# A change to a kernel

A Trainium2 kernel in raw Bass. Each change is traced through the code before it is run; then its result is given, and at the end why.

## The inputs

From the reference program:

~~~python
kernel_name = 'mk_seq_postln_d1_jaxref_r4_d4c86f'
_drawn_inputs = setup_inputs
def setup_inputs(seed: int=0):
    np.random.seed(seed)
    _w = jnp.asarray
    def _L0_attn_setup():
        import jax, jax.numpy as jnp
        import numpy as np
        B, T, D = (2, 512, 1024)
        H = 32
        HKV = 1
        HD = D // H
        key = jax.random.key(seed)
        ks = jax.random.split(key, 9)
        s = lambda fan_in: 1.0 / np.sqrt(fan_in)
        return {'x': jax.random.normal(ks[0], (B, T, D), dtype=jnp.float32), 'wq_w': jax.random.normal(ks[1], (H * HD, D), dtype=jnp.float32) * s(D), 'wq_b': jax.random.normal(ks[2], (H * HD,), dtype=jnp.float32) * 0.02, 'wk_w': jax.random.normal(ks[3], (HKV * HD, D), dtype=jnp.float32) * s(D), 'wk_b': jax.random.normal(ks[4], (HKV * HD,), dtype=jnp.float32) * 0.02, 'wv_w': jax.random.normal(ks[5], (HKV * HD, D), dtype=jnp.float32) * s(D), 'wv_b': jax.random.normal(ks[6], (HKV * HD,), dtype=jnp.float32) * 0.02, 'wo_w': jax.random.normal(ks[7], (D, H * HD), dtype=jnp.float32) * s(H * HD), 'wo_b': jax.random.normal(ks[8], (D,), dtype=jnp.float32) * 0.02}
    _L0_attn_in = _L0_attn_setup()
    def _L0_ffn_setup():
        import jax, jax.numpy as jnp
        import numpy as np
        FP8_MAX = 448.0
        EPS = 1e-12
        key = jax.random.key(seed)
        kx, kw = jax.random.split(key)
        x = jax.random.normal(kx, (8, 512, 1024), dtype=jnp.float32)
        weight = jax.random.normal(kw, (1024, 1024), dtype=jnp.float32) * 0.02
        return {'x': x, 'weight': weight}
    _L0_ffn_in = _L0_ffn_setup()
    _d = {'L0_attn_x': _L0_attn_in['x'], 'L0_attn_wq_w': _L0_attn_in['wq_w'], 'L0_attn_wq_b': _L0_attn_in['wq_b'], 'L0_attn_wk_w': _L0_attn_in['wk_w'], 'L0_attn_wk_b': _L0_attn_in['wk_b'], 'L0_attn_wv_w': _L0_attn_in['wv_w'], 'L0_attn_wv_b': _L0_attn_in['wv_b'], 'L0_attn_wo_w': _L0_attn_in['wo_w'], 'L0_attn_wo_b': _L0_attn_in['wo_b'], 'L0_ffn_weight': _L0_ffn_in['weight']}
    _x0 = _d['L0_attn_x']
    _d['L0_attn_x'] = jax.random.normal(jax.random.fold_in(jax.random.key(seed), 1), (2, 2048, 1024), dtype=_x0.dtype)
    del _x0
    return _d
def setup_inputs(seed=0):
    import zlib
    import numpy as np
    out = dict(_drawn_inputs(seed))
    spreads = {}
    factors = {'L0_attn_wq_b': 31.818, 'L0_attn_wk_b': 64.0, 'L0_attn_wo_b': 3.015}
    for name, (base, spread) in spreads.items():
        noise = np.random.default_rng([zlib.crc32(name.encode()), seed]).standard_normal(out[name].shape)
        drawn = base * np.exp(spread * noise) if base else spread * noise
        out[name] = jnp.asarray(drawn.astype(out[name].dtype))
    for name, factor in factors.items():
        out[name] = (out[name] * factor).astype(out[name].dtype)
    return out
~~~

## The kernel

This version passes the check below. Parts that the changes do not touch are left out, as marked.

~~~python
from contextlib import ExitStack
import concourse.bass as bass
from concourse import mybir
F32 = mybir.dt.float32
F32R = mybir.dt.float32r
BF16 = mybir.dt.bfloat16
I32 = mybir.dt.int32
ALU = mybir.AluOpType
ACT = mybir.ActivationFunctionType
AX = mybir.AxisListType
RMAX = bass.bass_isa.ReduceOp.max
P = 128
FP8_MAX = 448.0
# ... lines 14 to 17 left out
def build(nc, x_t, x, w_qkv, b_qkv, w_o, b_o, w_f, out, B, T, H):
    D = x.shape[1]
    HD = D // H
    KT = D // P
    NB = 512
    TB = B * T // NB
    JB = T // NB
    QT = NB // P
    TT = T // P
    TILES = B * TT
    HG = P // HD
    G = H // HG
    MT = G + 1
    NH = D // 512
    SR = 3 * HD
    SM = SR + 2
    SCALE = float(HD) ** -0.5
    SAFE_NORMS = (EXP_SAFE / SCALE) ** 2
    SLOTS = QT
    REPS = HD // HG
    FIXED = 4 + HG
    LN = 7
    LN2 = 6
    assert KT == B * G // 2
# ... lines 42 to 49 stand in the diff
    x_tiles = x.rearrange("(n p) d -> n p d", p=P)
    out_tiles = out.rearrange("(n p) d -> n p d", p=P)
    ctx = ExitStack()
    def sem(name):
        return ctx.enter_context(nc.semaphore(name))
    with ctx:
# ... lines 56 to 68 stand in the diff
            xt_raw = sb("xt_raw", [P, KT, NB], F32, s)
            xt_hi = sb("xt_hi", [P, 2, KT, NB], F32R, s)
            xt_lo0 = sb("xt_lo0", [P, KT, NB], F32R, s)
            with ExitStack() as s_stage:
                w_stage = sb("w_stage", [P, 2, KT, P], F32, s_stage)
# ... lines 74 to 91 stand in the diff
        with ExitStack() as s:
            wo_hi = sb("wo_hi", [P, KT, D], F32R, s)
# ... lines 94 to 110 stand in the diff
                end_res = sb("end_res", [P, QT, D], F32, s_end)
# ... lines 112 to 125 stand in the diff
            wf_lo = sb("wf_lo", [P, KT, D], F32R, s)
            s.enter_context(nc.sbuf_tensor("res_place", [P, D], F32))
            wf = sb("wf", [P, KT, D], F32, s)
            x1 = sb("x1", [P, 4, D], F32, s)
            x_sim = sb("x_sim", [P, 2, D], F32, s)
            xs_hi = sb("xs_hi", [P, 2, KT, P], F32R, s)
            xs_lo = sb("xs_lo", [P, 2, KT, P], F32R, s)
            y2 = sb("y2", [P, 2, D], F32, s)
            stats2 = sb("stats2", [P, 2, NH, 6], F32, s)
            moments2 = sb("moments2", [P, 2, 4], F32, s)
        bank = ctx.enter_context(nc.psum_tensor("bank", [P, 8, 512], F32))
        Y_BANK, DEN_BANK, KV_BANK = 7, 6, 6
# ... lines 138 to 147 left out
        qkv_done = sem("qkv_done")
        raw_ready = sem("raw_ready")
        sq_ready = sem("sq_ready")
        norm_done = sem("norm_done")
        norm_read = sem("norm_read")
        hi_cut = sem("hi_cut")
        lo_cut = sem("lo_cut")
# ... lines 155 to 161 stand in the diff
        k_sq = sem("k_sq")
# ... lines 163 to 174 stand in the diff
        m_turned = sem("m_turned")
        m_hi_cut, m_lo_cut = sem("m_hi_cut"), sem("m_lo_cut")
        m_sent = sem("m_sent")
        attend_go = sem("attend_go")
        wo_in = [sem(f"wo_in{i}") for i in range(4)]
# ... lines 180 to 186 stand in the diff
        masked = sem("masked")
        pv_done = sem("pv_done")
        acc_done = sem("acc_done")
        den_done = sem("den_done")
        den_read = sem("den_read")
        spread_done = sem("spread_done")
# ... lines 193 to 199 left out
        end_in = [sem(f"end_in{t}") for t in range(QT)]
        res_ready = sem("res_ready")
        ln1 = sem("ln1")
        x1_sent = sem("x1_sent")
        end_sent = sem("end_sent")
        piece_in = sem("piece_in")
        piece_clip = sem("piece_clip")
        piece_sent = sem("piece_sent")
# ... lines 208 to 221 left out
        SEQ_GROUPS = JB * G
        def key_tiles(j):
            return QT * (j + 1)
        def group(b, j, gp, r):
            return b * SEQ_GROUPS + (j * G + r) + gp * 2
# ... lines 227 to 229 left out
        def projected(b, j, gp):
            return b * TT + (j - 1) * QT + gp
        def stored_alone(b, j, gp):
            return b * (TT - QT) + (j - 1) * QT + gp
        def first_query(j, t):
            return P * max(0, t - QT * j)
        def pairs_of_groups(eng, b, body):
            for j in range(JB):
                first, last = int(j == 0), int(j == JB - 1)
# ... lines 239 to 250 left out
        def wait_apart(eng, semaphore, value):
            eng.wait_ge(semaphore, value)
            eng.sem_inc(passed, 1)
        def one(ap):
            return ap.rearrange("p a n -> p (a n)")
# ... lines 256 to 259 left out
        def _(sp):
# ... lines 261 to 266 left out
            for half in range(2):
                k = slice(half * KT // 2, (half + 1) * KT // 2)
                sp.dma_start(xt_raw[:, k], x_t[0, :, k]).then_inc(xt_in, 16)
                sp.wait_ge(xt_in, 16 * (half + 1))
            for m in range(1, MT):
                load_w(m)
            sp.dma_start(wf_tile[:], w_f[:, 0]).then_inc(wf_tile_in, 16)
            with sp.Fori(1, TB) as tb:
                for half in range(2):
                    k = slice(half * KT // 2, (half + 1) * KT // 2)
                    sp.wait_ge(xt_cut, tb * 2 + (half + 1))
                    sp.dma_start(xt_raw[:, k], x_t[bass.ds(tb, 1), :, k].rearrange("a p k n -> p (a k) n")).then_inc(xt_in, 16)
                    wait_apart(sp, xt_in, tb * 32 + 16 * (half + 1))
                sp.wait_ge(wf_tile_read, tb + 1)
                sp.dma_start(wf_tile[:], one(w_f[:, bass.ds(tb, 1)])).then_inc(wf_tile_in, 16)
# ... lines 282 to 290 stand in the diff
            sp.sem_inc(project_over, 1)
            needed = sp.value_load(flag[0:1, 0:1], min_val=0, max_val=1)
# ... lines 293 to 302 stand in the diff
                            head = bass.ds(hp * 2 + r, 1)
                            sp.wait_ge(m_turned, n + 1)
                            for rows, src in ((0, q_hi_m), (HD, q_lo_m), (2 * HD, q_hi_m)):
                                sp.dma_start(q_m[rows:rows + HD, r].bitcast(F32).rearrange("p (t n) -> p t n", n=NB),
# ... lines 307 to 345 stand in the diff
                pairs_of_groups(sp, b, body)
                for t in range(QT):
                    tile = projected(b, JB, t)
                    if t == 0:
# ... lines 350 to 356 stand in the diff
            sp.wait_ge(x1_sent, 16 * (TILES - B * QT + 1))
            for r in range(4):
                sp.dma_start(x1[:, r], x1_d[r]).then_inc(x1_in[r], 16)
            sp.wait_ge(end_sent, 16 * QT * (B + 1))
            with sp.Fori(1, TILES // 4) as i:
                for r in range(4):
                    sp.wait_ge(f_read, i * 4 + r + 1)
                    sp.dma_start(x1[:, r], x1_d[bass.ds(i * 4 + r, 1)].rearrange("a p d -> p (a d)")).then_inc(x1_in[r], 16)
# ... lines 365 to 367 left out
        def _(pool):
            pool.sem_inc(xt_cut, 2)
            nc.gpsimd.memset(ident[:], 0.0).then_inc(consts, 1)
            nc.gpsimd.memset(mask_bf[:], 0.0).then_inc(consts, 1)
# ... lines 372 to 375 left out
            nc.gpsimd.affine_select(out=ident[:], in_=ident[:], compare_op=ALU.not_equal, fill=1.0,
                                    base=0, pattern=[[-1, P]], channel_multiplier=1).then_inc(consts, 1)
            nc.gpsimd.affine_select(out=mask_bf[:], in_=mask_bf[:], compare_op=ALU.is_ge, fill=MASKED,
                                    base=0, pattern=[[-1, P]], channel_multiplier=1).then_inc(consts, 1)
            for h in range(HG):
                pool.wait_ge(consts, 7 + h)
# ... lines 382 to 387 stand in the diff
                wait_apart(pool, done, before + (NH + 2))
                nc.gpsimd.tensor_tensor(moments[:, 2:3], moments[:, 1:2], exponent[:], ALU.pow).then_inc(done, 1)
            def cut_x(i, r):
                tb = i * 2 + r
                wait_apart(pool, qkv_done, tb * MT + MT)
                if r == 1:
                    pool.wait_ge(w_cut, MT)
                for half in range(2):
                    k = slice(half * KT // 2, (half + 1) * KT // 2)
# ... lines 397 to 400 left out
                    nc.gpsimd.tensor_tensor(xt_lo[r][:, k], xt_raw[:, k], xt_hi[:, r, k].bitcast(F32), ALU.subtract).then_inc(xt_cut, 1)
            cut_x(0, 1)
            with pool.Fori(1, TB // 2) as i:
                for r in range(2):
                    cut_x(i, r)
# ... lines 406 to 428 stand in the diff
                    if j > 0:
                        tile = projected(b, j, gp)
                        wait_apart(pool, att_hi_cut, tile + 1)
                        heads = att[:, (j - 1) % 2 * G:(j - 1) % 2 * G + G, bass.ds(gp * P, P)]
                        nc.gpsimd.tensor_tensor(att_lo[:], heads, att_hi[:].bitcast(F32), ALU.subtract).then_inc(att_cut, 1)
                    for r in range(2):
                        n, s0 = group(b, j, gp, r), step(b, j, gp, r)
                        for i in range(QT):
                            t = QT * j + i
                            off = first_query(j, t)
                            wait_apart(pool, p_done, s0 * 2 + (2 * t + 4))
                            tri = prob[:, t % SLOTS, :, off:off + P]
                            nc.gpsimd.affine_select(out=tri, in_=tri, compare_op=ALU.is_ge, fill=0.0, base=0,
                                                    pattern=[[0, HG], [1, P]], channel_multiplier=-1).then_inc(masked, 1)
                        if j > 0 and r == 0:
                            pool.wait_ge(res_in, stored_alone(b, j, gp) * 16 + 16)
                            nc.gpsimd.tensor_tensor(res[:], res[:], bo[:], ALU.add).then_inc(res_ready, 1)
# ... lines 446 to 448 left out
                for t in range(QT):
                    tile = projected(b, JB, t)
                    pool.wait_ge(att_hi_cut, tile + 1)
                    heads = att[:, (JB - 1) % 2 * G:(JB - 1) % 2 * G + G, t * P:(t + 1) * P]
# ... lines 453 to 480 left out
        def _(act):
# ... lines 482 to 499 left out
            def send(tb, m):
                act.wait_ge(lo_cut, tb * G + (m + 3))
                rows = slice(m * P, (m + 1) * P)
                act.dma_start(q_hi_d[bass.ds(tb, 1), rows].rearrange("a p n -> p (a n)"), part_hi[:, m % 2].bitcast(F32)).then_inc(part_sent[m % 2], 16)
                act.dma_start(q_lo_d[bass.ds(tb, 1), rows].rearrange("a p n -> p (a n)"), part_lo[:, m % 2].bitcast(F32)).then_inc(part_sent[m % 2], 16)
            def add_bias(tb, m, at):
                act.wait_ge(qkv_done, tb * MT + (at + 1 + 2 * MT))
                if m == G:
                    nc.scalar.activation(one(kv[:, bass.ds(tb, 1)]), bank[:, KV_BANK], ACT.Identity, bias=bias[:, m:m + 1]).then_inc(raw_ready, 1)
                else:
                    u = tb * G + m
                    act.wait_ge(lo_cut, u + 1)
                    nc.scalar.activation(raw[:, m % 2], bank[:, m % 2], ACT.Identity, bias=bias[:, m:m + 1]).then_inc(raw_ready, 1)
                    act.wait_ge(norm_done, u + 1)
                    nc.scalar.activation(sq[:, m % 2], bank[:, m % 2], ACT.Square, bias=bias[:, m:m + 1]).then_inc(sq_ready, 1)
            with act.Fori(0, TB - 1) as tb:
                for m in range(MT):
                    add_bias(tb, m, m)
                    if m >= 1:
                        send(tb, m - 1)
            def square_keys(tb):
                act.wait_ge(centred, tb // JB + 1)
# ... lines 522 to 532 stand in the diff
                if m >= 1:
                    send(TB - 1, m - 1)
# ... lines 535 to 547 stand in the diff
            act.wait_ge(qkv_done, (TB + 2) * MT)
            act.dma_start(bo[:], b_o).then_inc(bo_in, 16)
            for k in range(4):
                upper_wo(k)
            for k in range(4, KT):
                act.wait_ge(wo_cut, k - 3)
# ... lines 554 to 558 left out
            with act.If(needed == 1):
                act.sem_inc(m_sent, 32 * JB)
                with act.Fori(0, B) as b:
                    with act.Fori(0, H) as h:
                        act.wait_ge(m_lo_cut, b * H + h + 2)
                        for c, part in ((0, max_hi), (1, max_lo)):
                            for j in range(JB):
                                act.dma_start(max_d[c].rearrange("t h (q p) -> (t h) q p", p=P)[bass.ds(b * (JB * H) + j * H + h, 1)].rearrange("a q p -> (a q) p"),
                                              part[j * QT:(j + 1) * QT].bitcast(F32)).then_inc(m_sent, 16)
            with act.Fori(0, B) as b:
                act.wait_ge(end_sent, b * (16 * QT) + 16 * QT)
                act.wait_ge(ln1, b * (TT * LN) + LN)
                def body(j, gp, first, last):
                    for r in range(2):
                        s0 = step(b, j, gp, r)
                        for t in range(key_tiles(j)):
                            off = first_query(j, t)
                            act.wait_ge(pv_done, s0 + (t + 1))
                            act.wait_ge(acc_done, s0 + (t + 1))
                            for p in range(2):
                                act.wait_ge(s_done, s0 * 2 + (2 * t + p + 2))
                                nc.scalar.activation(prob[:, t % SLOTS, 2 * p:2 * p + 2, off:NB], bank[:, 2 * p:2 * p + 2, off:NB],
                                                     ACT.Exp, scale=SCALE).then_inc(p_done, 1)
                            if t == 1 and not (first and r == 0):
                                act.wait_ge(pv_done, s0 + SLOTS)
                                nc.scalar.activation(group_before(j, gp, r), bank[:, 4 + (1 - r)], ACT.Copy).then_inc(pv_moved, 1)
                            if j > 0 and r == 0 and t == key_tiles(j) // 2 - 1:
# ... lines 586 to 591 stand in the diff
                nc.scalar.activation(att[:, (JB - 1) % 2 * G + G - 1], bank[:, 5], ACT.Copy).then_inc(pv_moved, 1)
                def end_store(t):
                    tile = projected(b, JB, t)
                    act.wait_ge(ln1, tile * LN + (LN + 6))
                    act.dma_start(x1_d[bass.ds(tile, 1)].rearrange("a p d -> p (a d)"), end_res[:, t]).then_inc(end_sent, 16)
                for t in range(QT):
                    act.wait_ge(att_ready, b * SEQ_GROUPS + (SEQ_GROUPS + 2))
                    act.wait_ge(y_done, projected(b, JB, t) * 2 + 2)
                    heads = att[:, (JB - 1) % 2 * G:(JB - 1) % 2 * G + G, t * P:(t + 1) * P]
                    nc.scalar.activation(end_hi[:, t % 2], heads, ACT.Copy).then_inc(att_hi_cut, 1)
                    if t >= 2:
                        end_store(t - 2)
                end_store(QT - 2)
                end_store(QT - 1)
# ... lines 606 to 609 left out
            def upper(r, n):
                act.wait_ge(t_done, n + 3)
                act.wait_ge(f_done, n + 1)
                nc.scalar.activation(xs_hi[:, r % 2].rearrange("p k n -> p (k n)"),
                                     bank[:, 2 * (r % 2):2 * (r % 2) + 2].rearrange("p k n -> p (k n)"), ACT.Copy).then_inc(t_hi, 1)
# ... lines 615 to 628 left out
        def _(dve):
# ... lines 630 to 661 left out
            def cut_queries(tb, m, at):
# ... lines 663 to 667 left out
                nc.vector.tensor_tensor(part_lo[:, m % 2], raw[:, m % 2], part_hi[:, m % 2].bitcast(F32), ALU.subtract).then_inc(lo_cut, 1)
                if m >= 1:
                    norm(tb, m - 1)
                if m == 1:
                    dve.wait_ge(wf_tile_in, tb * 16 + 16)
                    nc.vector.tensor_reduce(amax_w[:, bass.ds(tb, 1)], wf_tile[:], AX.X, ALU.max, apply_absolute_value=True).then_inc(wf_tile_read, 1)
            def sum_keys(tb, at):
                dve.wait_ge(raw_ready, tb * MT + (at + 3))
                nc.vector.reduce_sum(centre_part[0:SR, bass.ds(tb, 1)], one(kv[0:SR, bass.ds(tb, 1)]), AX.X).then_inc(k_summed, 1)
            with dve.Fori(0, TB - 1) as tb:
# ... lines 678 to 681 left out
            def centre_keys(b):
                keys = kv[0:SR, b * JB:(b + 1) * JB]
                dve.wait_ge(k_summed, TB + 2 * b)
                nc.vector.reduce_sum(centre[0:SR, b:b + 1], centre_part[0:SR, b * JB:(b + 1) * JB], AX.X).then_inc(k_summed, 1)
                dve.wait_ge(k_summed, TB + 2 * b + 1)
                nc.vector.tensor_scalar(centre[0:SR, b:b + 1], centre[0:SR, b:b + 1], 1.0 / T, None, ALU.mult).then_inc(k_summed, 1)
                dve.wait_ge(k_summed, TB + 2 * b + 2)
# ... lines 689 to 696 stand in the diff
            sum_keys(TB - 1, 0)
            for m in range(G):
                cut_queries(TB - 1, m, m + 1)
                if m < 2:
                    centre_keys(m)
                if m == 2:
                    dve.wait_ge(v_turned, 1)
                    nc.vector.tensor_copy(v_t[:].rearrange("p t q d -> p (t q d)"), bank[:, 4:6].rearrange("p a n -> p (a n)")).then_inc(v_copied, 1)
# ... lines 705 to 712 left out
            nc.vector.memset(small[:, 0:3], 0.0).then_inc(bound_steps, 1)
            dve.wait_ge(bound_steps, 1)
            nc.vector.tensor_reduce(small[:, 0:1], norms[:, :, 0:G], AX.XY, ALU.max).then_inc(bound_steps, 1)
            nc.vector.tensor_reduce(small[0:HD, 1:2], one(norms[0:HD, :, G:MT]), AX.X, ALU.max).then_inc(bound_steps, 1)
            nc.vector.tensor_reduce(small[:, 2:3], amax_w[:], AX.X, ALU.max).then_inc(bound_steps, 1)
# ... lines 718 to 763 left out
            with dve.Fori(0, B) as b:
                def body(j, gp, first, last):
                    for r in range(2):
                        n, s0 = group(b, j, gp, r), step(b, j, gp, r)
                        NT = key_tiles(j)
                        dve.wait_ge(den_done, n + 1)
                        for t in range(NT):
                            off = first_query(j, t)
                            if t >= 1:
                                dve.wait_ge(p_done, s0 * 2 + (2 * t + 4))
                                if t >= QT * j:
                                    dve.wait_ge(masked, n * QT + (t - QT * j + 1))
                                new = prob[:, t % SLOTS, :, off:NB]
                                if t == 1:
                                    if off > 0:
                                        nc.vector.tensor_copy(acc[:, r, :, 0:off], prob[:, 0, :, 0:off])
                                    nc.vector.tensor_tensor(acc[:, r, :, off:NB], prob[:, 0, :, off:NB], new, ALU.add).then_inc(acc_done, 2)
                                else:
                                    dve.wait_ge(acc_done, s0 + (t + SLOTS))
                                    nc.vector.tensor_tensor(acc[:, r, :, off:NB], acc[:, r, :, off:NB], new, ALU.add).then_inc(acc_done, 1)
                            if t == 2 and not (first and r == 0):
                                invert(n - 1)
                            if t == 3 and not (first and r == 0):
                                normalise_group(n - 1, group_before(j, gp, r))
# ... lines 788 to 796 stand in the diff
                                    add_residual(res[:], tile, 0, Y_BANK)
                                if r == 1 and t == min(NT // 2 + 4, NT - 1):
                                    add_residual(res[:], tile, 1, Y_BANK)
                                    dve.wait_ge(y_read, tile * 2 + 4)
                                    moments_of(res[:], stats[:, 0], moments[:, 0], ln1, tile * LN + LN)
                                if r == 1 and t == NT - 1:
                                    normalise(res[:], moments[:, 0], ln1, tile * LN + LN)
                                    largest(res[:], tile)
                pairs_of_groups(dve, b, body)
                invert(b * SEQ_GROUPS + (SEQ_GROUPS - 1))
                normalise_group(b * SEQ_GROUPS + (SEQ_GROUPS - 1), att[:, (JB - 1) % 2 * G + G - 1])
                def end_normalise(t):
                    tile = projected(b, JB, t)
                    normalise(end_res[:, t], moments[:, t % 2], ln1, tile * LN + LN)
# ... lines 811 to 871 left out
        def _(pe):
# ... lines 873 to 886 left out
            def project(tb, r, m):
# ... lines 888 to 892 left out
                dst = bank[:, m % 2 if m < G else KV_BANK]
                for k in range(KT):
                    if k % (KT // 2) == 0:
                        pe.wait_ge(xt_cut, tb * 2 + (2 + k // (KT // 2) + 1))
                    for a, c in THREE:
                        last = nc.tensor.matmul(dst, (w_hi, w_lo)[a][:, m, k], (xt_hi[:, r], xt_lo[r])[c][:, k],
# ... lines 899 to 909 left out
            def turn_values():
                pe.wait_ge(raw_ready, (TB - 1) * MT + 3)
                for tt in range(TILES):
                    tb, q = tt // QT, tt % QT
                    last = nc.tensor.transpose(bank[:, 4 + tt // (TILES // 2), tt % (TILES // 2) * HD:(tt % (TILES // 2) + 1) * HD],
                                               kv[SR:P, tb, q * P:(q + 1) * P], ident[SR:P, SR:P])
                last.then_inc(v_turned, 1)
            def key_norm(tb):
# ... lines 918 to 920 left out
                nc.tensor.matmul(bank[:, 6 + tb % 2], head_sum[0:HD, :], k_square[0:HD, tb % 2], start=True, stop=True).then_inc(k_norm_done, 1)
# ... lines 922 to 931 left out
            norm(TB - 1, G - 1)
            pe.wait_ge(flag_ready, 1)
            needed = pe.value_load(flag[0:1, 0:1], min_val=0, max_val=1)
# ... lines 935 to 941 stand in the diff
                            pe.wait_ge(m_q_in[r], b * (48 * H // 2) + hp * 48 + 48)
                            for q in range(TT):
                                pe.wait_ge(m_s_read, n * TT + (q + 1))
                                if q == 0:
                                    pe.wait_ge(m_lo_cut, n + 1)
                                queries = q_m[:, r, q * P:(q + 1) * P]
                                for c in range(q // 4 + 1):
# ... lines 949 to 961 stand in the diff
                for i in range(len(todo) * part // parts, len(todo) * (part + 1) // parts):
                    k, a, c = todo[i]
                    last = nc.tensor.matmul(bank[:, y_bank], (hi, lo)[a][:, k], (wo_hi, wo_lo)[c][:, k, cols],
# ... lines 965 to 977 stand in the diff
                    for h in range(HG):
                        for c in range(QT):
                            last = nc.tensor.matmul(bank[c * HD:(c + 1) * HD, DEN_BANK, 0:P], head_col[:, h], acc[:, r, h, c * P:(c + 1) * P],
                                                    start=(h == 0), stop=(h == HG - 1), skip_group_check=True)
                    last.then_inc(den_done, 1)
                def spread_out(n):
                    pe.wait_ge(den_read, n + 1)
# ... lines 985 to 991 stand in the diff
                    NT = key_tiles(j)
                    for r in range(2):
                        n, s0 = group(b, j, gp, r), step(b, j, gp, r)
                        for t in range(NT):
                            if t + 1 < NT:
                                scores(s0, j, r, t + 1)
                            elif not (last_pair and r == 1):
                                pe.wait_ge(q_in, n * 64 + 128)
                                scores(s0 + NT, 0, 1 - r, 0)
                            off = first_query(j, t)
                            if t == 0:
                                pe.wait_ge(pv_moved, n + 1)
                            pe.wait_ge(p_done, s0 * 2 + (2 * t + 4))
# ... lines 1005 to 1011 stand in the diff
                                pe.wait_ge(acc_done, s0 + SLOTS)
                                denominators(n - 1, 1 - r)
                            if t == 3 and not (first and r == 0):
                                spread_out(n - 1)
                            if j > 0 and t in (window := projection_steps(j, r)):
                                if t == window[0]:
                                    tile = projected(b, j, gp)
                                    pe.wait_ge(wo_cut, KT)
                                    pe.wait_ge(att_cut, tile + 1)
                                    pe.wait_ge(y_read, tile * 2 + (r + 2))
                                half_projection(att_hi, att_lo, r, Y_BANK, t - window[0], len(window))
                pairs_of_groups(pe, b, body)
                pe.wait_ge(acc_done, (b + 1) * SEQ_STEPS + SLOTS)
                denominators(b * SEQ_GROUPS + (SEQ_GROUPS - 1), 1)
                spread_out(b * SEQ_GROUPS + (SEQ_GROUPS - 1))
                for t in range(QT):
                    tile = projected(b, JB, t)
                    pe.wait_ge(att_cut, tile + 1)
                    for half in range(2):
                        if t == 0 and half == 0:
                            pe.wait_ge(y_read, tile * 2 + 2)
                            pe.wait_ge(att_ready, b * SEQ_GROUPS + (SEQ_GROUPS + 2))
# ... lines 1034 to 1036 left out
            def turn(r, n):
                pe.wait_ge(sim_ready, n * 2 + 2)
                pe.wait_ge(t_lo, n + 1)
                for k in range(KT):
                    last = nc.tensor.transpose(bank[:, 2 * (r % 2) + k // 4, (k % 4) * P:(k % 4 + 1) * P], x_sim[:, r % 2, k * P:(k + 1) * P], ident[:])
                last.then_inc(t_done, 1)
            def product(r, n):
                pe.wait_ge(t_lo, n + 3)
                pe.wait_ge(f_read, n + 3)
                for h in range(NH):
                    cols = slice(h * 512, (h + 1) * 512)
                    for k in range(KT):
                        pe.wait_ge(wf_cut, k + 1)
                        for a, c in THREE:
                            last = nc.tensor.matmul(bank[:, 4 + 2 * (r % 2) + h], (xs_hi, xs_lo)[a][:, r % 2, k], (wf_hi, wf_lo)[c][:, k, cols],
# ... lines 1052 to 1066 left out
def kernel(L0_attn_x, L0_attn_wq_w, L0_attn_wq_b, L0_attn_wk_w, L0_attn_wk_b, L0_attn_wv_w, L0_attn_wv_b,
# ... lines 1068 to 1072 left out
    B, T, D = x.shape
# ... lines 1074 to 1077 left out
    blocks = flat.reshape(-1, 512, kt, P).transpose(0, 3, 2, 1)
# ... lines 1079 to 1095 left out
~~~

## The check

Each version is built for the chip and then run in the instruction-level simulator with its race detector on. The run must end, and the outputs must be finite and agree with the reference within bounds. A version can fail by a data race, a semaphore race, a deadlock, NaN or inf, wrong values, a read of memory that it has not written, or a refusal by the build. The simulator fills memory that was never written with NaN and refuses most reads of bytes that still belong to an earlier tile.

## Change 1, to the kernel above

~~~diff
--- before.py
+++ after.py
@@ -42,8 +42,6 @@
     assert HG == 4 and NH == 2 and TB == KT and G == 2 * QT and JB % 2 == 0 and TILES % 4 == 0
     q_hi_d = nc.dram_tensor("q_hi_d", (TB, H * HD, NB), F32).ap()
     q_lo_d = nc.dram_tensor("q_lo_d", (TB, H * HD, NB), F32).ap()
-    k_st_d = nc.dram_tensor("k_st_d", (TB, SR, NB), F32).ap()
-    v_d = nc.dram_tensor("v_d", (TB, P, QT, HD), F32).ap()
     max_d = nc.dram_tensor("max_d", (2, TB, H, NB), F32).ap()
     wf_sim_d = nc.dram_tensor("wf_sim_d", (P, KT, D), F32).ap()
     x1_d = nc.dram_tensor("x1_d", (TILES, P, D), F32).ap()
@@ -56,13 +54,16 @@
         def sb(name, shape, dt=F32, stack=ctx):
             return stack.enter_context(nc.sbuf_tensor(name, shape, dt))
         ident = sb("ident", [P, P])
-        ident_bf = sb("ident_bf", [P, P], BF16)
-        mask_bf = sb("mask_bf", [P, P], BF16)
         amax_x = sb("amax_x", [P, TILES])
         amax_w = sb("amax_w", [P, KT])
         small = sb("small", [P, 32])
         exponent = sb("exponent", [P, 1])
         flag = sb("flag", [P, 1], I32)
+        v_t = sb("v_t", [P, TB, QT, HD])
+        head_col = sb("head_col", [P, HG, HD])
+        spread = sb("spread", [P, QT, P])
+        stats = sb("stats", [P, 2, NH, 6])
+        moments = sb("moments", [P, 2, 4])
         with ExitStack() as s:
             w_hi = sb("w_hi", [P, MT, KT, P], F32R, s)
             w_lo = sb("w_lo", [P, MT, KT, P], F32R, s)
@@ -74,18 +75,18 @@
             xt_lo1 = sb("xt_lo1", [P, KT, NB], F32R, s)
             kv = sb("kv", [P, TB, NB], F32, s)
             bias = sb("bias", [P, MT], F32, s)
+            ident_bf = sb("ident_bf", [P, P], BF16, s)
+            mask_bf = sb("mask_bf", [P, P], BF16, s)
             head_sum = sb("head_sum", [P, P], F32R, s)
             raw = sb("raw", [P, 2, NB], F32, s)
             sq = sb("sq", [P, 2, NB], F32R, s)
             part_hi = sb("part_hi", [P, 2, NB], F32R, s)
             part_lo = sb("part_lo", [P, 2, NB], F32R, s)
             wf_tile = sb("wf_tile", [P, D], F32, s)
-            v_t = sb("v_t", [P, TB, QT, HD], F32, s)
             norms = sb("norms", [P, TB, MT], F32, s)
             centre = sb("centre", [P, B], F32, s)
             centre_part = sb("centre_part", [P, TB], F32, s)
             zeros = sb("zeros", [P, NB], F32, s)
-            k_top = sb("k_top", [P, 2, NB], F32R, s)
             k_square = sb("k_square", [P, 2, NB], F32R, s)
             xt_lo = (xt_lo0, xt_lo1)
             wo_stage = xt_raw[:].rearrange("p (s a) n -> p s (a n)", s=4)
@@ -94,17 +95,18 @@
             bo = sb("bo", [P, D], F32, s)
             wo_lo = sb("wo_lo", [P, KT, D], F32R, s)
             res = sb("res", [P, D], F32, s)
+            att_hi = sb("att_hi", [P, KT, P], F32R, s)
+            att_lo = sb("att_lo", [P, KT, P], F32R, s)
+            r_den = sb("r_den", [P, P], F32, s)
+            s.enter_context(nc.sbuf_tensor("wo_stage_rest", [P, 2 * D - P], F32))
+            q_st = sb("q_st", [SM, 2, HG, NB], F32R, s)
             acc = sb("acc", [P, 2, HG, NB], F32, s)
+            keys = sb("keys", [SM, TB, NB], F32R, s)
             with ExitStack() as s_maxima:
                 q_m = sb("q_m", [SR, 2, T], F32R, s_maxima)
-                k_m = sb("k_m", [SR, T], F32R, s_maxima)
                 row_max = sb("row_max", [P, TT], F32, s_maxima)
                 max_hi = sb("max_hi", [TT, P], F32R, s_maxima)
                 max_lo = sb("max_lo", [TT, P], F32R, s_maxima)
-            k_st = sb("k_st", [SM, T], F32R, s)
-            v_sb = sb("v_sb", [P, TT, HD], F32, s)
-            q_st = sb("q_st", [SM, 2, HG, NB], F32R, s)
-            att = sb("att", [P, 2 * G, NB], F32, s)
             with ExitStack() as s_prob:
                 prob = sb("prob", [P, SLOTS, HG, NB], F32, s_prob)
             with ExitStack() as s_end:
@@ -112,14 +114,7 @@
                 end_hi = sb("end_hi", [P, 2, KT, P], F32R, s_end)
                 end_lo = sb("end_lo", [P, 2, KT, P], F32R, s_end)
             s.enter_context(nc.sbuf_tensor("prob_place", [P, SLOTS, HG, NB], F32))
-            head_col = sb("head_col", [P, HG, HD], F32, s)
-            spread = sb("spread", [P, QT, P], F32, s)
-            r_den = sb("r_den", [P, P], F32, s)
-            wf_piece = sb("wf_piece", [P, D], F32, s)
-            att_hi = sb("att_hi", [P, KT, P], F32R, s)
-            att_lo = sb("att_lo", [P, KT, P], F32R, s)
-            stats = sb("stats", [P, 2, NH, 6], F32, s)
-            moments = sb("moments", [P, 2, 4], F32, s)
+            att = sb("att", [P, 2 * G, NB], F32, s)
         with ExitStack() as s:
             wf_hi = sb("wf_hi", [P, KT, D], F32R, s)
             s.enter_context(nc.sbuf_tensor("bo_place", [P, D], F32))
@@ -155,7 +150,6 @@
         part_sent = [sem("part_sent0"), sem("part_sent1")]
         k_summed = sem("k_summed")
         centred = sem("centred")
-        k_top_cut = sem("k_top_cut")
         k_hi_cut = sem("k_hi_cut")
         k_lo_cut = sem("k_lo_cut")
         v_copied = sem("v_copied")
@@ -163,12 +157,10 @@
         k_norm_done = sem("k_norm_done")
         k_norm_read = sem("k_norm_read")
         v_turned = sem("v_turned")
-        kv_sent = sem("kv_sent")
         bound_steps = sem("bound_steps")
         bound_all = sem("bound_all")
         flag_ready = sem("flag_ready")
         project_over = sem("project_over")
-        m_k_in = sem("m_k_in")
         m_q_in = [sem("m_q_in0"), sem("m_q_in1")]
         m_s_done = sem("m_s_done")
         m_s_read = sem("m_s_read")
@@ -180,7 +172,6 @@
         wo_hi_cut, wo_cut = sem("wo_hi_cut"), sem("wo_cut")
         bo_in = sem("bo_in")
         fixed = sem("fixed")
-        kv_in = sem("kv_in")
         q_in = sem("q_in")
         s_done = sem("s_done")
         p_done = sem("p_done")
@@ -282,9 +273,21 @@
             sp.wait_ge(xt_cut, 2 * TB + 2)
             for k in range(4):
                 sp.dma_start(wo_stage[:, k], w_o[:, k]).then_inc(wo_in[k], 16)
+            q_hi_h = q_hi_d.rearrange("t (h p) n -> (t h) p n", p=HD)
+            q_lo_h = q_lo_d.rearrange("t (h p) n -> (t h) p n", p=HD)
+            max_h = max_d.rearrange("c t h n -> c (t h) n")
+            def load_queries(n, slot):
+                heads = bass.ds(n * HG, HG)
+                sp.dma_start(q_st[0:HD, slot].bitcast(F32), q_hi_h[heads].rearrange("h p n -> p h n")).then_inc(q_in, 16)
+                sp.dma_start(q_st[HD:2 * HD, slot].bitcast(F32), q_lo_h[heads].rearrange("h p n -> p h n")).then_inc(q_in, 16)
+                sp.dma_start(q_st[2 * HD:SR, slot].bitcast(F32), q_hi_h[heads].rearrange("h p n -> p h n")).then_inc(q_in, 16)
+            def load_maxima(n, slot):
+                sp.dma_start(q_st[SR:SM, slot].bitcast(F32), max_h[:, bass.ds(n * HG, HG)]).then_inc(q_in, 16)
+                wait_apart(sp, q_in, n * 64 + 64)
             for s in part_sent:
-                sp.wait_ge(s, 32 * (TB * G // 2 + 1))
-            sp.wait_ge(kv_sent, 16 * (B + 1))
+                sp.wait_ge(s, 32 * (G // 2 + 1))
+            sp.wait_ge(qkv_done, (TB + 1) * MT)
+            load_queries(0, 0)
             sp.wait_ge(zeros_sent, 32 * H * TB // P)
             sp.wait_ge(flag_ready, 1)
             sp.wait_ge(qkv_done, (TB + 2) * MT)
@@ -293,10 +296,10 @@
             with sp.If(needed == 1):
                 q_hi_m = q_hi_d.rearrange("t (h p) n -> h p t n", p=HD)
                 q_lo_m = q_lo_d.rearrange("t (h p) n -> h p t n", p=HD)
+                for s in part_sent:
+                    sp.wait_ge(s, 32 * (TB * G // 2 + 1))
                 with sp.Fori(0, B) as b:
                     blocks = bass.ds(b * JB, JB)
-                    sp.wait_ge(m_turned, b * H + 2)
-                    sp.dma_start(k_m[:].bitcast(F32).rearrange("r (t n) -> r t n", n=NB), k_st_d[blocks].rearrange("t r n -> r t n")).then_inc(m_k_in, 16)
                     with sp.Fori(0, H // 2) as hp:
                         for r in range(2):
                             n = b * H + r + hp * 2
@@ -307,39 +310,33 @@
                                              src[head, :, blocks].rearrange("a p t n -> (a p) t n")).then_inc(m_q_in[r], 16)
                 sp.wait_ge(m_sent, 32 * JB * (B * H + 1))
             sp.sem_inc(attend_go, 1)
-            q_hi_h = q_hi_d.rearrange("t (h p) n -> (t h) p n", p=HD)
-            q_lo_h = q_lo_d.rearrange("t (h p) n -> (t h) p n", p=HD)
-            max_h = max_d.rearrange("c t h n -> c (t h) n")
-            def load_q(n, slot):
-                heads = bass.ds(n * HG, HG)
-                sp.dma_start(q_st[0:HD, slot].bitcast(F32), q_hi_h[heads].rearrange("h p n -> p h n")).then_inc(q_in, 16)
-                sp.dma_start(q_st[HD:2 * HD, slot].bitcast(F32), q_lo_h[heads].rearrange("h p n -> p h n")).then_inc(q_in, 16)
-                sp.dma_start(q_st[2 * HD:SR, slot].bitcast(F32), q_hi_h[heads].rearrange("h p n -> p h n")).then_inc(q_in, 16)
-                sp.dma_start(q_st[SR:SM, slot].bitcast(F32), max_h[:, heads]).then_inc(q_in, 16)
-                wait_apart(sp, q_in, n * 64 + 64)
-            with sp.Fori(0, B) as b:
-                sp.wait_ge(den_done, b * SEQ_GROUPS + 2)
-                blocks = bass.ds(b * JB, JB)
-                sp.dma_start(k_st[0:SR].bitcast(F32).rearrange("r (t n) -> r t n", n=NB), k_st_d[blocks].rearrange("t r n -> r t n")).then_inc(kv_in, 16)
-                sp.dma_start(v_sb[:].rearrange("p (t q) d -> p t (q d)", q=QT), v_d[blocks].rearrange("t p q d -> p t (q d)")).then_inc(kv_in, 16)
-                load_q(b * SEQ_GROUPS, 0)
+            load_maxima(0, 0)
+            for b in range(B):
                 def body(j, gp, first, last):
                     if j == 0:
                         piece = b * (G // 2) + gp
                         sp.wait_ge(piece_sent, piece * 16 + 16)
-                        sp.dma_start(wf_piece[:], one(w_f[:, bass.ds(piece, 1)])).then_inc(piece_in, 16)
+                        if b > 0:
+                            sp.wait_ge(x1_sent, stored_alone(b, 1, 0) * 16 + 16)
+                        sp.dma_start(res[:], one(w_f[:, bass.ds(piece, 1)])).then_inc(piece_in, 16)
                     if j > 0:
                         tile = projected(b, j, gp)
                         sp.wait_ge(x1_sent, stored_alone(b, j, gp) * 16 + 16)
+                        if j == 1:
+                            sp.wait_ge(piece_sent, (b + 1) * (G // 2) * 16 + 16)
                         sp.wait_ge(ln1, tile * LN + LN)
                         sp.dma_start(res[:], x_tiles[bass.ds(tile, 1)].rearrange("a p d -> p (a d)")).then_inc(res_in, 16)
                     for r in range(2):
-                        if not (last and r == 1):
+                        if not (b == B - 1 and last and r == 1):
                             sp.wait_ge(s_done, step(b, j, gp, r) * 2 + 1)
-                            load_q(group(b, j, gp, r) + 1, 1 - r)
+                            load_queries(group(b, j, gp, r) + 1, 1 - r)
+                            load_maxima(group(b, j, gp, r) + 1, 1 - r)
+                        if b == 0 and first and r == 0:
+                            for s in part_sent:
+                                sp.wait_ge(s, 32 * (TB * G // 2 + 1))
                         if j == 0 and r == 0:
                             sp.wait_ge(piece_clip, piece * 2 + 2)
-                            sp.dma_start(one(wf_sim_d[:, bass.ds(piece, 1)]), wf_piece[:]).then_inc(piece_sent, 16)
+                            sp.dma_start(one(wf_sim_d[:, bass.ds(piece, 1)]), res[:]).then_inc(piece_sent, 16)
                     if j > 0:
                         sp.wait_ge(ln1, tile * LN + (LN + 6))
                         sp.dma_start(x1_d[bass.ds(tile, 1)].rearrange("a p d -> p (a d)"), res[:]).then_inc(x1_sent, 16)
@@ -350,7 +347,7 @@
                         sp.wait_ge(pv_done, (b + 1) * SEQ_STEPS + SLOTS)
                         sp.wait_ge(acc_done, (b + 1) * SEQ_STEPS + SLOTS)
                     sp.dma_start(end_res[:, t], x_tiles[bass.ds(tile, 1)].rearrange("a p d -> p (a d)")).then_inc(end_in[t], 16)
-            sp.wait_ge(den_done, B * SEQ_GROUPS + 2)
+            sp.wait_ge(spread_done, B * SEQ_GROUPS)
             sp.wait_ge(piece_sent, 16 * (KT + 1))
             for k in range(KT):
                 sp.dma_start(wf[:, k], wf_sim_d[:, k]).then_inc(wf_in[k], 16)
@@ -382,6 +379,13 @@
                 nc.gpsimd.memset(head_sum[h * HD:(h + 1) * HD, h * HD:(h + 1) * HD].bitcast(F32), 1.0).then_inc(consts, 1)
             pool.wait_ge(consts, 7 + HG)
             nc.gpsimd.tensor_copy(ident_bf[:], ident[:]).then_inc(consts, 1)
+            nc.gpsimd.memset(head_col[:], 0.0).then_inc(fixed, 1)
+            nc.gpsimd.memset(spread[:], 0.0).then_inc(fixed, 1)
+            pool.wait_ge(fixed, 2)
+            for h in range(HG):
+                nc.gpsimd.memset(head_col[:, h, h * REPS:(h + 1) * REPS], 1.0).then_inc(fixed, 1)
+            nc.gpsimd.affine_select(out=spread[:].rearrange("p c (h d) -> p (c h) d", d=HD), in_=spread[:].rearrange("p c (h d) -> p (c h) d", d=HD),
+                                    compare_op=ALU.not_equal, fill=1.0, base=0, pattern=[[-REPS, QT * HG], [0, HD]], channel_multiplier=1).then_inc(fixed, 1)
             def inverse_deviation(moments, done, before):
                 wait_apart(pool, done, before + (NH + 1))
                 nc.gpsimd.tensor_scalar(moments[:, 1:2], moments[:, 1:2], LN_EPS, None, ALU.add).then_inc(done, 1)
@@ -406,23 +410,12 @@
             for pair in range(TB // 2):
                 blocks = slice(2 * pair, 2 * pair + 2)
                 pool.wait_ge(k_sq, 2 * pair + 2)
-                if pair >= 1:
-                    pool.wait_ge(k_lo_cut, pair)
-                nc.gpsimd.tensor_copy(k_top[2 * HD:SR], kv[2 * HD:SR, blocks]).then_inc(k_top_cut, 1)
-                nc.gpsimd.tensor_copy(kv[0:2 * HD, blocks].bitcast(F32R), kv[0:2 * HD, blocks]).then_inc(k_hi_cut, 1)
+                nc.gpsimd.tensor_copy(keys[0:SR, blocks], kv[0:SR, blocks]).then_inc(k_hi_cut, 1)
+            nc.gpsimd.memset(keys[SR:SM].bitcast(F32), -1.0).then_inc(fixed, 1)
+            pool.wait_ge(fixed, FIXED)
             pool.wait_ge(bound_steps, 4)
             nc.gpsimd.partition_all_reduce(small[:, 3:6], small[:, 0:3], P, RMAX).then_inc(bound_all, 1)
             pool.wait_ge(attend_go, 1)
-            nc.gpsimd.memset(k_st[SR:SM].bitcast(F32), -1.0).then_inc(fixed, 1)
-            pool.wait_ge(fixed, 1)
-            nc.gpsimd.memset(head_col[:], 0.0).then_inc(fixed, 1)
-            nc.gpsimd.memset(spread[:], 0.0).then_inc(fixed, 1)
-            pool.wait_ge(fixed, 3)
-            for h in range(HG):
-                nc.gpsimd.memset(head_col[:, h, h * REPS:(h + 1) * REPS], 1.0).then_inc(fixed, 1)
-            nc.gpsimd.affine_select(out=spread[:].rearrange("p c (h d) -> p (c h) d", d=HD), in_=spread[:].rearrange("p c (h d) -> p (c h) d", d=HD),
-                                    compare_op=ALU.not_equal, fill=1.0, base=0, pattern=[[-REPS, QT * HG], [0, HD]], channel_multiplier=1).then_inc(fixed, 1)
-            pool.wait_ge(fixed, FIXED)
             pool.wait_ge(bo_in, 16)
             with pool.Fori(0, B) as b:
                 def body(j, gp, first, last):
@@ -522,11 +515,6 @@
                 if tb >= 2:
                     act.wait_ge(k_norm_done, tb - 1)
                 nc.scalar.activation(k_square[0:HD, tb % 2], kv[0:HD, tb], ACT.Square).then_inc(k_sq, 1)
-            def send_keys(b):
-                act.wait_ge(k_hi_cut, JB // 2 * (b + 1))
-                act.wait_ge(k_lo_cut, JB // 2 * (b + 1))
-                blocks = slice(b * JB, (b + 1) * JB)
-                act.dma_start(k_st_d[blocks].rearrange("t r n -> r t n"), kv[0:SR, blocks]).then_inc(kv_sent, 16)
             add_bias(TB - 1, G, 0)
             for m in range(G):
                 add_bias(TB - 1, m, m + 1)
@@ -535,13 +523,7 @@
                 if 2 <= m < 6:
                     square_keys(2 * m - 4)
                     square_keys(2 * m - 3)
-                if m == 3:
-                    act.wait_ge(v_copied, 1)
-                    act.dma_start(v_d.rearrange("t p q d -> p t (q d)"), v_t[:].rearrange("p t q d -> p t (q d)")).then_inc(kv_sent, 16)
-                if m == 6:
-                    send_keys(0)
             send(TB - 1, G - 1)
-            send_keys(1)
             def upper_wo(k):
                 act.wait_ge(wo_in[k % 4], 16 * (k // 4 + 1))
                 nc.scalar.activation(wo_hi[:, k], wo_stage[:, k % 4], ACT.Copy).then_inc(wo_hi_cut, 1)
@@ -586,6 +568,7 @@
                                 act.wait_ge(att_ready, b * SEQ_GROUPS + (j * G + 2))
                                 act.wait_ge(y_done, projected(b, j, gp) * 2 + 4)
                                 heads = att[:, (j - 1) % 2 * G:(j - 1) % 2 * G + G, bass.ds(gp * P, P)]
+                                act.wait_ge(wo_cut, KT)
                                 nc.scalar.activation(att_hi[:], heads, ACT.Copy).then_inc(att_hi_cut, 1)
                 pairs_of_groups(act, b, body)
                 act.wait_ge(pv_done, (b + 1) * SEQ_STEPS + SLOTS)
@@ -689,8 +672,8 @@
                 nc.vector.tensor_scalar(keys, keys, centre[0:SR, b:b + 1], None, ALU.subtract).then_inc(centred, 1)
             def lower_keys(pair):
                 blocks = slice(2 * pair, 2 * pair + 2)
-                dve.wait_ge(k_top_cut, pair + 1)
-                nc.vector.tensor_tensor(kv[2 * HD:SR, blocks].bitcast(F32R), kv[2 * HD:SR, blocks], k_top[2 * HD:SR].bitcast(F32), ALU.subtract).then_inc(k_lo_cut, 1)
+                dve.wait_ge(k_hi_cut, pair + 1)
+                nc.vector.tensor_tensor(keys[2 * HD:SR, blocks], kv[2 * HD:SR, blocks], keys[2 * HD:SR, blocks].bitcast(F32), ALU.subtract).then_inc(k_lo_cut, 1)
             def key_norm(tb):
                 dve.wait_ge(k_norm_done, tb + 1)
                 nc.vector.reduce_max(norms[:, tb, G:MT], bank[:, 6 + tb % 2], AX.X).then_inc(k_norm_read, 1)
@@ -788,9 +771,9 @@
                             if j == 0 and r == 0 and t == 2:
                                 piece = b * (G // 2) + gp
                                 dve.wait_ge(piece_in, piece * 16 + 16)
-                                nc.vector.tensor_scalar(wf_piece[:], wf_piece[:], small[:, 15:16], FP8_MAX, ALU.mult, ALU.min).then_inc(piece_clip, 1)
+                                nc.vector.tensor_scalar(res[:], res[:], small[:, 15:16], FP8_MAX, ALU.mult, ALU.min).then_inc(piece_clip, 1)
                                 dve.wait_ge(piece_clip, piece * 2 + 1)
-                                nc.vector.tensor_scalar(wf_piece[:], wf_piece[:], -FP8_MAX, None, ALU.max).then_inc(piece_clip, 1)
+                                nc.vector.tensor_scalar(res[:], res[:], -FP8_MAX, None, ALU.max).then_inc(piece_clip, 1)
                             if j > 0:
                                 tile = projected(b, j, gp)
                                 if r == 1 and t == 1:
@@ -935,7 +918,6 @@
             with pe.If(needed == 1):
                 pe.sem_inc(m_turned, 2)
                 with pe.Fori(0, B) as b:
-                    wait_apart(pe, m_k_in, b * 16 + 16)
                     with pe.Fori(0, H // 2) as hp:
                         for r in range(2):
                             n = b * H + r + hp * 2
@@ -949,13 +931,15 @@
                                     own = c == q // 4
                                     width = (q % 4 + 1) * P if own else 512
                                     dst = bank[:, 4 * (q % 2) + c]
-                                    nc.tensor.matmul(dst[:, 0:width], queries, k_m[:, c * 512:c * 512 + width], start=True, stop=not own)
+                                    nc.tensor.matmul(dst[:, 0:width], queries, one(keys[0:SR, bass.ds(b * JB + c, 1), 0:width]), start=True, stop=not own)
                                     if own:
                                         last = nc.tensor.matmul(dst[:, width - P:width], ident_bf[:], mask_bf[:], start=False, stop=True)
                                 last.then_inc(m_s_done, 1)
                             pe.wait_ge(m_s_read, n * TT + (TT + 2))
                             nc.tensor.transpose(bank[0:TT, 0, 0:P], row_max[:], ident[:]).then_inc(m_turned, 1)
             pe.wait_ge(fixed, FIXED)
+            pe.wait_ge(k_lo_cut, TB // 2)
+            pe.wait_ge(v_copied, 1)
             def half_projection(hi, lo, half, y_bank, part, parts):
                 todo = [(k, a, c) for k in range(KT) for a, c in THREE]
                 cols = slice(half * 512, (half + 1) * 512)
@@ -965,13 +949,13 @@
                                             start=(i == 0), stop=(i == len(todo) - 1), skip_group_check=True)
                 if part == parts - 1:
                     last.then_inc(y_done, 1)
-            with pe.Fori(0, B) as b:
+            for b in range(B):
                 def scores(s0, j, slot, t):
                     off = first_query(j, t)
                     for p in range(2):
                         pe.wait_ge(p_done, s0 * 2 + (2 * t + p + 1))
                         for h in (2 * p, 2 * p + 1):
-                            last = nc.tensor.matmul(bank[:, h, off:NB], k_st[:, t * P:(t + 1) * P], q_st[:, slot, h, off:NB], start=True, stop=True)
+                            last = nc.tensor.matmul(bank[:, h, off:NB], keys[:, b * JB + t // QT, t % QT * P:(t % QT + 1) * P], q_st[:, slot, h, off:NB], start=True, stop=True)
                         last.then_inc(s_done, 1)
                 def denominators(n, r):
                     pe.wait_ge(att_ready, n + 2)
@@ -985,7 +969,6 @@
                     for c in range(QT):
                         last = nc.tensor.matmul(bank[:, DEN_BANK, c * P:(c + 1) * P], spread[:, c], r_den[:], start=True, stop=True)
                     last.then_inc(spread_done, 1)
-                wait_apart(pe, kv_in, b * 32 + 32)
                 pe.wait_ge(q_in, b * (SEQ_GROUPS * 64) + 64)
                 scores(b * SEQ_STEPS, 0, 0, 0)
                 def body(j, gp, first, last_pair):
@@ -1005,7 +988,7 @@
                             if t >= QT * j:
                                 pe.wait_ge(masked, n * QT + (t - QT * j + 1))
                             for h in range(HG):
-                                last = nc.tensor.matmul(bank[h * HD:(h + 1) * HD, 4 + r, off:NB], v_sb[:, t], prob[:, t % SLOTS, h, off:NB],
+                                last = nc.tensor.matmul(bank[h * HD:(h + 1) * HD, 4 + r, off:NB], v_t[:, b * JB + t // QT, t % QT], prob[:, t % SLOTS, h, off:NB],
                                                         start=(t == 0), stop=(t == NT - 1), skip_group_check=True)
                             last.then_inc(pv_done, 1)
                             if t == 1 and not (first and r == 0):
~~~

### Trace

1. The diff in order.
- DRAM: `k_st_d` and `v_d` go.
- Permanent SBUF: `v_t`, `head_col`, `spread`, `stats`, `moments` join; `ident_bf` and `mask_bf` move to the first phase; `k_top` goes.
- Second phase: `att_hi`, `att_lo`, `r_den`, a 7680-byte gap, `q_st`, `acc` and `keys` follow `res`; `k_m`, `k_st`, `v_sb`, `wf_piece` go; `att` is last.
- Semaphores `k_top_cut`, `kv_sent`, `m_k_in`, `kv_in` go.
- SP: queries of group 0 load early, maxima later; `b` is a Python loop; weight pieces pass through `res`; the `wf` load waits on `spread_done`.
- Pool: constants are built early; keys are cut straight into `keys`.
- ACT: key and value stores go; a `wo_cut` wait precedes `att_hi`.
- DVE: `lower_keys` works on `keys`; clipping works on `res`.
- PE: reads `keys` and `v_t`; new waits on `k_lo_cut` and `v_copied`.

2. Constants: B=2, T=2048, TB=8, JB=4, QT=4, TT=16, G=8, MT=9, HD=32, SR=96, SM=98, SEQ_GROUPS=32. Permanent bytes: 512+128+32+128+32+32 (small ones padded) +4096+512+2048+96+32 = 7648. Second phase: 73728 up to the end of `res`, +4096+4096+512+7680 = 90112, +16384 `q_st` = 106496, +16384 `acc` = 122880, +16384 `keys` = 139264, +32768 `prob` = 172032, +32768 `att` = 204800. The sum is 212448. The Trainium skill's SBUF page gives about 208 KiB usable, 212992. It fits by a few hundred bytes. The first phase ends near 200096, so 207744 in all.

3. Overlays. `att_hi`, `att_lo`, `r_den` and the gap cover exactly `xt_raw` (73728 to 90112), `q_st` covers `xt_hi[:, 0]`, `acc` covers `xt_hi[:, 1]`, `keys` covers `xt_lo0`, `q_m` covers `xt_lo1`. `att` covers everything from `bias` on.

4. Does `load_queries(0, 0)` overwrite a live `xt_hi[:, 0]`? Its last reader is block 6. `add_bias` waits `tb * MT + (at + 1 + 2 * MT)`, so `qkv_done` starts from 18; block 6 is complete at 18+63 = 81 = `(TB + 1) * MT`. Closed. Its DRAM source is block 0, four sends per parity at 32 each, from a start of 32: 160 = `32 * (G // 2 + 1)`. The full wait for later blocks comes before group 2's queries are loaded; group 1 is still in block 0.

5. Does Pool write `keys` over a live `xt_lo0`? `k_sq` comes from ACT after `add_bias(TB - 1, G, 0)`, which waits for 82, past 81. Closed. DVE then reads `keys[2 * HD:SR]` after `k_hi_cut` reaches pair+1, both inputs at partition 64. Rows 0 to 63 hold the high part and 64 to 95 the low part, as before. Rows 96 and 97 get -1 by memset.

6. `fixed`: 2 memsets, 4 head memsets, 1 select, 1 key memset = 8 = `FIXED`. The wait for 2 is met only by the first two memsets. Closed.

7. In PE's `If`, `keys` is read before the `k_lo_cut` wait, which stands after the block. Are the keys ordered there? PE waited on `flag_ready`, reached after the bound computation. That needs the key norms and the Pool reduce, which follows all four key copies in Pool order. The DVE call sites of `lower_keys` are left out. A call before `tensor_reduce(small...)` is covered by the strict FIFO that the PSUM page states for VectorE. No fault is shown.

8. `v_t[:, b * JB + t // QT, t % QT]` matches `turn_values`' order tt = tb*4+q. `v_copied` is waited for. The key slice `keys[:, b * JB + t // QT, ...]` takes the same tile of 128 keys as before.

9. `att` over `part_hi`/`part_lo` (9280 to 17472 bytes into `att`, slots 4 to 8): slot 4 is written during group 5. Group 2's `q_in` already follows the full `part_sent` wait, and PE, then ACT, follow it. `zeros` is covered by `zeros_sent` before `attend_go`, and `mask_bf` by the maxima finishing. Closed.

10. `att_hi` lies on stage slot 0, and `act.wait_ge(wo_cut, KT)` guards it. `att_lo` follows `att_hi_cut`. `r_den` lies on slot 2; which engine cuts `wo_lo` is left out.

11. Query prefetch across sequences: group 31 now loads group 32 into slot 0. PE for b=1 waits for 32*64+64, the value after that load. Closed.

12. Now `res` as the piece buffer. For b=0, piece 0 follows `qkv_done` 90, so `w_lo` is free. Pieces 1 to 3 wait for `piece_sent`. At j=1, `(b + 1) * 4 * 16 + 16` = 80 covers four pieces.

13. For b=1, gp=0: piece 4 waits `piece_sent` >= 80 and `x1_sent` >= 12*16+16 = 208, meaning the last tile of j=3 was stored. Then `sp.dma_start(res[:], ...)` writes `res`. Are all other users of `res` finished? On DVE that tile ends with `normalise(res[:], ...)` and then `largest(res[:], tile)`. `LN` is 7: two statistics, the aggregate, Pool's add and power, normalise as the sixth, leaving `largest` as the seventh. `LN2 = 6`, for the last layer norm, fits this.

14. The store waits only for `tile * LN + (LN + 6)`, the sixth step. So `x1_sent` says that normalise and the store are done, not that `largest` has read `res`. The ordinary tile load adds `sp.wait_ge(ln1, tile * LN + LN)`, which waits for the previous tile's seventh step. The new piece load has no such wait.

15. Could another SP wait between them cover it? The end section waits for `pv_done` and `acc_done` at `(b + 1) * SEQ_STEPS + SLOTS`. The last `acc_done` increment comes from the add at t = NT-1, which DVE issues before normalise and `largest`. The four `end_res` loads add no `ln1` wait. `piece_sent` 80 belongs to j=0. ACT waits on `ln1` at the start of b=1, but SP waits on nothing from ACT before this DMA. Nothing orders the DVE read of `res` before the DMA write.

16. Third phase: `wf` covers `att_hi`, `att_lo`, `r_den` and `q_st`. `spread_done` reaches 64 at the last spread, after PE's final reads of `r_den` and `q_st`. `x1` over `acc` follows too. Closed.

17. Weighing: space, counts, keys and values hold on the printed lines. The open pair found is the DMA of piece 4 into `res` against `largest` on the last separately stored tile of sequence 0. It exists on every schedule as a missing order, although the store's latency would usually hide it in the values. The forecast is a data race; the remaining doubt is the unseen body of `largest`.

Verdict before the run: it fails with a data race (chance of passing: 27 in 100).

### Result

The version failed with a data race.

~~~text
RaceCondition: Single-core race (core 0)
WRITE(res) without proper synchronization with prior op READ(res) which is DVE instruction #714, but this WRITE is only synchronized with DVE instructions through #713. The current op is SDMA packets on HWDGE queue of SP (qSPDynamicHW) engines 0,1,2,3,4,5,6,7,8,9,10,11,12,13,14,15 (#206 on engine 0).
Prior Instruction I-6127 : DVE TensorReduce out=[dt.float32@amax_x_set:R[DVE_tmp_6130][[32, 128], [1, 1]]] in=[dt.float32@res_set:[[1024, 128], [1, 1024]]] op=AluOpType.max axis=AxisListType.X apply_absolute_value=True  update:S[ln1]++1
Current Instruction I-599 :  SP DMACopy wait:S[x1_sent]>=208 out=[dt.float32@res_set:[[1024, 128], [1, 1024]]] in=[dt.float32@w_f_set+4096:[[8192, 128], [1, 1024]]] queue=qSPDynamicHW mode=Copy oob_is_err=True cce_op=AluOpType.bypass single_packet=False ant_dge_precooked=True  update:S[piece_in]+=16
~~~

## Trying a fix

Steps 13 to 15 found it: I-599 loads piece 4 into `res` behind `piece_sent`>=80 and `x1_sent`>=208, neither of which orders it after DVE #714, `largest` of tile 11, which reads `res`. The load needs `ln1`>=91. The new layout likely exposes `end_res` to `xs_lo` and `y2` similarly, so its `end_sent` wait moves earlier.

~~~diff
--- before.py
+++ after.py
@@ -319,4 +319,5 @@
                         if b > 0:
                             sp.wait_ge(x1_sent, stored_alone(b, 1, 0) * 16 + 16)
+                            sp.wait_ge(ln1, projected(b - 1, JB, 0) * LN + LN)
                         sp.dma_start(res[:], one(w_f[:, bass.ds(piece, 1)])).then_inc(piece_in, 16)
                     if j > 0:
@@ -353,7 +354,7 @@
                 sp.dma_start(wf[:, k], wf_sim_d[:, k]).then_inc(wf_in[k], 16)
             sp.wait_ge(x1_sent, 16 * (TILES - B * QT + 1))
+            sp.wait_ge(end_sent, 16 * QT * (B + 1))
             for r in range(4):
                 sp.dma_start(x1[:, r], x1_d[r]).then_inc(x1_in[r], 16)
-            sp.wait_ge(end_sent, 16 * QT * (B + 1))
             with sp.Fori(1, TILES // 4) as i:
                 for r in range(4):
~~~

`projected(0, JB, 0)` is 12, so the wait is 12 * 7 + 7 = 91, reached only when `largest` of tile 11 ends. Later `ln1` increments follow it, DVE's in DVE order and Pool's behind Pool's own waits on `ln1`. Neither wait depends on work that SP issues afterwards, so no deadlock appears, and no space is added. The remaining risk is another overlay race in the new layout, hidden until now, perhaps in left-out lines. Chance of passing: 79 in 100.

The patched version passed the check.

The run confirms that the patched version passes, though not on a chip. The `ln1` wait cures the reported fault. The moved `end_sent` wait rests on a guess at left-out lines, was not run alone and is unproven; it also holds the `x1` loads back until the last end stores have landed. "The new layout likely exposes `end_res` to `xs_lo` and `y2`" is half wrong: `y2` already lay partly over `end_res` before.

## Why change 1 failed

The rule comes from the message: a DMA's write must be synchronised with every earlier read of the same bytes by a compute engine. Before the change pieces went through `wf_piece`, so the only DMAs that wrote `res` were tile loads, each behind `sp.wait_ge(ln1, tile * LN + LN)`. A chip is exposed too: the overview page of the Trainium skill calls unsynchronised concurrent access to the same memory a real hazard.

The trace in hindsight. The forecast was right. Steps 13 and 14 decided it, and the message confirms the pair that step 17 named.

Step 15 overstates in "SP waits on nothing from ACT before this DMA": SP waits on `part_sent`, raised by ACT's DMAs, in sequence 0. What holds is that none of SP's waits after tile 11's store follows `largest`.

Steps 7 and 10 rest on left-out lines, the call sites of `lower_keys` and the engine that cuts `wo_lo`; step 13 partly infers the seven steps. The message settles that the reduce raises `ln1`. The patched version keeps the new layout and passes, so those doubts close for the checker on the paths that the run took. Step 16 leaves out the third-phase tensors that lie over `end_res`: `xs_lo` covers slots 0 and 1, and `y2` slots 2 and 3. No printed run tests that overlay in the failing version's order, since the patched version also moves the `end_sent` wait.

To carry over. When a change sends a second kind of load through a shared buffer, list every reader of the previous contents. A semaphore for the outgoing store does not cover a compute read issued after the step that released the store.
